# Adapter-conditioned gated MLP, grouped-query attention and top-4 mixture of experts

A Trainium2 kernel in raw Bass, and a series of changes to it. Each change is traced through the code, then its result is given.

The kernel runs five engine programs in one `nc.Block()`, ordered only by counting semaphores. Matmul operands are split into an F32R high part and a low part, and `product` issues three matmuls for each pair into PSUM. After the gated MLP, `attend` walks the eight 128-row tiles: the tensor engine scores tile t while it projects tile t + 1 and turns the head outputs of tile t - 1. The PSUM tensors `wide`, `ringT` and `ringA` are reused by successive stages, the reuse released by semaphores. Routing then runs in two groups of six and two tiles, and sixteen experts follow with double-buffered weights, their results accumulating in `wide` on top of the residual that `seed` puts there.

## The inputs

The reference program's inputs, by name, type and shape:

~~~text
x: float32 [32, 32, 256]
itok_B_0_7: int32 [32]
L0_cond_Wg: float32 [256, 1024]
L0_cond_Wu: float32 [256, 1024]
L0_cond_Wd: float32 [1024, 256]
L0_cond_Ag: float32 [8, 256, 16]
L0_cond_Bg: float32 [8, 16, 1024]
L0_cond_Au: float32 [8, 256, 16]
L0_cond_Bu: float32 [8, 16, 1024]
L0_cond_Ad: float32 [8, 1024, 16]
L0_cond_Bd: float32 [8, 16, 256]
L0_ffn_ln_w: float32 [256]
L0_ffn_ff_ln_w: float32 [256]
L0_ffn_wq: float32 [256, 2048]
L0_ffn_wk: float32 [256, 512]
L0_ffn_wv: float32 [256, 512]
L0_ffn_wo: float32 [2048, 256]
L0_ffn_wg: float32 [256, 16]
L0_ffn_w1: float32 [16, 256, 256]
L0_ffn_w3: float32 [16, 256, 256]
L0_ffn_w2: float32 [16, 256, 256]
~~~

## The kernel

This version passes the check below. Parts that the changes do not touch are left out, as marked.

~~~python
from contextlib import ExitStack
import numpy as np
import concourse.bass as bass
from concourse import mybir
ALU = mybir.AluOpType
ACT = mybir.ActivationFunctionType
F32 = mybir.dt.float32
F32R = mybir.dt.float32r
I32 = mybir.dt.int32
U32 = mybir.dt.uint32
AX = mybir.AxisListType
P = 128
SEQ = 32
D = 256
KD = D // P
T = 1024
NT = T // P
SPT = P // SEQ
GROUP = 512
NG = T // GROUP
TPG = GROUP // P
X_STEP, XA_STEP, ROWS_STEP = 2, 4, 12
ROUTE = (0, NT - 2, NT)
ROUTE_STEPS = 10
HID = 1024
MH = HID // P
NAD = 8
RANK = 16
HEADS, KVH, HD = 32, 8, 64
QPK = HEADS // KVH
KVP = KVH // 2
QKC = (HEADS + KVH) * HD // GROUP
NE, TOPK = 16, 4
EPS = 1e-5
SCALE = 1.0 / 8.0
WG, WU, BG, BU, WD, AD, MCOLS = 0, 256, 512, 640, 768, 1024, 1152
AG, AU, BD, HCOLS = 0, 256, 512, 768
QCHUNKS = (HEADS + 2 * KVH) * HD // GROUP
OCHUNKS = 4
ECOLS = 3 * KD * D
C_COS, C_SIN, C_MASK, C_LN, C_FF, C_EXP, C_EPS, CCOLS = 0, 64, 128, 384, 386, 388, 389, 390
def build(nc, x, seq_adapter, cond_head, cond_w, qkv_w, wo_w, gate_w, expert_w, norms, consts, out):
    with ExitStack() as ctx:
# ... lines 44 to 50 left out
        def pair(name, shape):
            return sb(name + "_hi", shape, F32R), sb(name + "_lo", shape, F32R)
        def sem(name):
            return ctx.enter_context(nc.semaphore(name))
        def ps(name, shape):
            return ctx.enter_context(nc.psum_tensor(name, shape, F32))
# ... lines 57 to 140 left out
        w_dram = nc.dram_tensor("moe_weights", (NE, NT, P), F32, kind="Internal").ap()
# ... lines 142 to 152 left out
        NCH = 1 + MH + QCHUNKS + OCHUNKS + 1
# ... lines 154 to 202 left out
        FIRST_QKV = len(chunks)
        chunks += [(qkv_w[:, c, :], qkvw_hi[:, c, :, :].rearrange("p k n -> p (k n)"),
                    qkvw_lo[:, c, :, :].rearrange("p k n -> p (k n)")) for c in range(QCHUNKS)]
        FIRST_WO = len(chunks)
# ... lines 207 to 214 left out
        def wait(eng, semaphore, value):
            if isinstance(value, int) and value <= 0:
                return
            eng.wait_ge(semaphore, value)
        def xT_bank(g, k):
            return gu[0][k] if g == 0 else wide[:, 3, :]
        def xa_bank(g, i):
            return gu[1][i] if g == 0 else wide[:, 3, :]
        def attn_bank(t):
            return wide[:, 3, D:2 * D] if isinstance(t, int) and t == 0 else ringT[:, 1, D:2 * D]
        def kl_bank(moe):
            return wide[:, 3 - (moe - (NT - 2)), :] if isinstance(moe, int) and moe >= NT - 2 else ringT[:, 1, :]
# ... lines 227 to 233 left out
        def o_turned(a, oT):
            return (oT[:, a * QPK:(a + 1) * QPK, :].rearrange("p g (s q) -> p g s q", s=SPT),
                    ringT[:, a % 2, :].rearrange("p (s g q) -> p g s q", s=SPT, g=QPK))
        def lo_part(lo, full, hi):
            return dict(out=lo, in0=full, in1=hi.bitcast(F32), op=ALU.subtract)
        block = ctx.enter_context(nc.Block())
        @block.sync
        def _(sp):
            def raw(n, src, cols):
                wait(sp, lo_done, n - 1)
                sp.dma_start(staging[:, n % 2, 0:cols], src).then_inc(raw_in[n % 2], 16)
# ... lines 245 to 255 left out
            def spread_v(t):
                sp.wait_ge(v_lo_done, t + 1)
                wait(sp, o_full, t)
                for src, dst in ((v_hi, v_blk_hi), (v_lo, v_blk_lo)):
                    for q in range(SPT):
                        row = slice(q * SEQ, (q + 1) * SEQ)
                        sp.dma_start(dst[row, :, q, :].bitcast(F32), src[row, :].bitcast(F32).rearrange("p (h d) -> p h d", d=HD)).then_inc(v_spread, 16)
            sp.wait_ge(blocks_zero, 2)
            spread_v(0)
            for n in range(FIRST_WO + 2, NCH):
# ... lines 266 to 292 left out
        def _(pool):
            def load_hi(n):
                pool.dma_start(chunks[n][1], chunks[n][0]).then_inc(hi_in[n], 16)
            for n in range(FIRST_QKV):
                load_hi(n)
                if n == 0:
                    pool.memset(ident[:, :], 0.0).then_inc(ident_zero, 1)
                    pool.iota(eidx[:, :], pattern=[[1, NE]], base=0, channel_multiplier=0).then_inc(eidx_done, 1)
                    pool.iota(part_id[:, :], pattern=[[0, 1]], base=0, channel_multiplier=1).then_inc(mask_step, 1)
                    pool.memset(cst[:, C_EXP:C_EXP + 1], -0.5).then_inc(powers_set, 1)
                    pool.memset(cst[:, C_EPS:C_EPS + 1], EPS).then_inc(powers_set, 1)
                    pool.wait_ge(ident_zero, 1)
                    pool.affine_select(out=ident[:, :], in_=ident[:, :], compare_op=ALU.not_equal, fill=1.0,
                                       base=0, pattern=[[-1, P]], channel_multiplier=1).then_inc(ident_done, 1)
            def split(n):
                _src, hi, lo = chunks[n]
# ... lines 309 to 327 left out
            def attention_rows(t):
                wait(pool, kl_full, t)
                pool.tensor_tensor(hrow[:, 1, :], resid[:, t, :], rstd1[:, bass.ds(t, 1)].broadcast_to([P, D]),
                                   ALU.mult).then_inc(h_ready, 1)
# ... lines 332 to 340 left out
            def shift(t):
                pool.wait_ge(zmax_done, t + 1)
                zv = z[:, :, :, :].rearrange("p a n k -> p (a n) k")
                pool.tensor_tensor(zv, zv, zmax[:, :].unsqueeze(2).broadcast_to([P, KVH * SPT, SEQ]),
                                   ALU.subtract).then_inc(z_shifted, 1)
            def moe_rows(t):
                pool.wait_ge(meansq2_done, t + 1)
                pool.tensor_tensor(shifted2[:, :], meansq2[:, :], cst[:, C_EPS:C_EPS + 1], ALU.add).then_inc(shifted2_done, 1)
                pool.wait_ge(shifted2_done, t + 1)
                pool.tensor_tensor(rstd2[:, :], shifted2[:, :], cst[:, C_EXP:C_EXP + 1], ALU.pow).then_inc(rstd2_done, 1)
                pool.wait_ge(rstd2_done, t + 1)
                if not (isinstance(t, int) and t == 0):
                    pool.wait_ge(kl_full, t + 4)
                pool.tensor_tensor(hrow[:, 0, :], resid[:, t, :], rstd2[:, 0:1].broadcast_to([P, D]),
                                   ALU.mult).then_inc(h2_ready, 1)
# ... lines 356 to 363 left out
            rope_add(0, 3)
            pool.memset(v_blk_lo[:, :, :, :].rearrange("p h s d -> p (h s d)").bitcast(F32), 0.0).then_inc(blocks_zero, 1)
            rope_add(0, 4)
            for n in range(FIRST_WO, FIRST_WO + OCHUNKS):
                load_hi(n)
            pool.wait_ge(rstd1_done, NG)
            def attend(t, moe=True, rows=True, attn=True):
                if rows:
                    attention_rows(t + 2)
                if moe:
                    moe_rows(t - 2)
                shift(t)
                if attn:
                    for c in range(QKC):
                        rope_add(t + 1, c)
            attend(0, moe=False)
            for n in range(FIRST_WO, NCH):
                split(n)
            attend(1, moe=False)
            attend(2)
            with pool.Fori(3, NT - 2) as t:
                attend(t)
            attend(NT - 2, rows=False)
            attend(NT - 1, rows=False, attn=False)
            def expert_load(e, b, first=False):
                if not first:
                    pool.wait_ge(m_used, 4 * (e - 1))
                pool.dma_start(ew_hi[:, b, :], expert_w[bass.ds(e, 1), :, :].rearrange("o p n -> (o p) n")
                               ).then_inc(ew_hi_in[b], 16)
            def expert_lo(e, b, i):
                pool.wait_ge(ew_hi_in[b], 16 * (i + 1))
                pool.wait_ge(ew_raw_in[b], 16 * (i + 1))
                pool.tensor_tensor(**lo_part(ew_lo[:, b, :], ew_raw[:, b, :], ew_hi[:, b, :])).then_inc(ew_lo_done, 1)
            def experts(i, first=False, last=False):
                for b in range(2):
                    e = i * 2 + b
                    if not (last and b == 1) and not (first and b == 0):
                        expert_load(e + 1, 1 - b)
                        expert_lo(e + 1, 1 - b, i + b)
            pool.wait_ge(v_full, NT)
            expert_load(0, 0, True)
            expert_lo(0, 0, 0)
            moe_rows(NT - 2)
            expert_load(1, 1, True)
            expert_lo(1, 1, 0)
            moe_rows(NT - 1)
            experts(0, first=True)
            with pool.Fori(1, NE // 2 - 1) as i:
                experts(i)
            experts(NE // 2 - 1, last=True)
        @block.scalar
        def _(act_e):
            def copy(out, in_, scale=None):
                if scale is None:
                    return act_e.activation(out, in_, ACT.Copy)
                return act_e.activation(out, in_, ACT.Copy, scale=scale)
            def x_hi(g, k):
                act_e.wait_ge(xT_full, KD * g + k + 1)
                copy(xT[g][0][:, k, :], xT_bank(g, k)).then_inc(xT_hi_done, 1)
            def xa_hi(g, i):
                act_e.wait_ge(xa_masked, 2 * g + i + 1)
                copy(xa_parts[g][0][:, i, :], xa[:, i, :]).then_inc(xa_hi_done, 1)
            def down_a_hi(g):
                act_e.wait_ge(da_masked, g + 1)
                copy(da_hi[:, :], xa[:, 1, :]).then_inc(da_hi_done, 1)
# ... lines 429 to 443 left out
            def kl_hi(moe, attn):
                if moe is not None:
                    for k in range(KD):
                        last = copy(h2T_hi[:, k, bass.ds(moe * P, P)], kl_bank(moe)[:, k * P:(k + 1) * P],
                                    cst[:, C_FF + k:C_FF + k + 1])
                    last.then_inc(h2T_hi_done, 1)
                if attn is not None:
                    for k in range(KD):
                        last = copy(hT_hi[:, k, :], attn_bank(attn)[:, k * P:(k + 1) * P],
                                    cst[:, C_LN + k:C_LN + k + 1])
                    last.then_inc(hT_hi_done, 1)
            def v_part(t):
                act_e.wait_ge(v_full, t + 1)
                wait(act_e, zsum_done, t)
                wait(act_e, v_spread, 16 * 2 * SPT * t)
                copy(v_hi[:, :], ringA[:, 1, :]).then_inc(v_hi_done, 1)
            def residual_square(t):
                act_e.wait_ge(x1_done, t + 1)
                wait(act_e, shifted2_done, t)
                act_e.wait_ge(meansq1_done, NT) if isinstance(t, int) and t == 0 else wait(act_e, meansq2_done, t)
                act_e.activation(hrow[:, 0, :], resid[:, t, :], ACT.Square, scale=D ** -0.5,
                                 accum_out=meansq2[:, :]).then_inc(meansq2_done, 1)
            def turned_hi(t):
                for c in range(QKC):
                    act_e.wait_ge(qkT_full, QKC * t + c + 1)
                    for dst, src in turned(c, 0, qT_hi):
                        last = copy(dst, src)
                    last.then_inc(qkT_hi_done, 1)
            def outputs_hi(t, a):
                act_e.wait_ge(oT_full, KVP * t + a + 1)
                copy(*o_turned(a, oT_hi)).then_inc(oT_hi_done, 1)
            def attend(t, before=True, attn=True, moe=True, rows=True):
                if moe:
                    residual_square(t - 2)
                if before:
                    outputs_hi(t - 1, 0)
                    outputs_hi(t - 1, 1)
                act_e.wait_ge(z_shifted, t + 1)
                zv = z[:, :, :, :].rearrange("p a n k -> p (a n k)")
                act_e.activation(zv, zv, ACT.Exp).then_inc(prob_done, 1)
                if before:
                    outputs_hi(t - 1, 2)
                    outputs_hi(t - 1, 3)
                for j in range(2):
                    act_e.wait_ge(pT_full, 2 * t + j + 1)
                    copy(pT_hi[:, j * 4:(j + 1) * 4, :].rearrange("p a n -> p (a n)"), ringT[:, j, :]).then_inc(pT_hi_done, 1)
                if attn:
                    v_part(t + 1)
                    turned_hi(t + 1)
                if rows or moe:
                    act_e.wait_ge(kl_full, t + 3)
                    kl_hi(t - 2 if moe else None, t + 2 if rows else None)
            for k in range(KD):
                x_hi(0, k)
            for i in range(2):
                xa_hi(0, i)
            for s in range(MH * NG):
                hidden(s)
                if X_STEP <= s < X_STEP + KD:
                    x_hi(1, s - X_STEP)
                elif XA_STEP <= s < XA_STEP + 2:
                    xa_hi(1, s - XA_STEP)
                elif s % MH == 0 and s > 0:
                    down_a_hi(s // MH - 1)
                elif s == MH + 1:
                    rows_out(0)
                elif s == ROWS_STEP:
                    act_e.wait_ge(cst_in, 32)
# ... lines 512 to 514 left out
            rows_out(1)
            act_e.wait_ge(meansq1_done, NT)
            v_part(0)
            act_e.wait_ge(kT_zero, 1)
            turned_hi(0)
            act_e.wait_ge(kl_full, 2)
            kl_hi(None, 1)
            attend(0, before=False, moe=False)
            attend(1, moe=False)
            attend(2)
            with act_e.Fori(3, NT - 2) as t:
                attend(t)
            attend(NT - 2, rows=False)
            attend(NT - 1, attn=False, rows=False)
            residual_square(NT - 2)
            for a in range(KVP):
                outputs_hi(NT - 1, a)
            act_e.wait_ge(kl_full, NT + 3)
            kl_hi(NT - 2, None)
            def route_exp(g):
                ts = slice(ROUTE[g], ROUTE[g + 1])
                act_e.wait_ge(route_step, ROUTE_STEPS * g + 2)
                act_e.activation(tope[:, ts, :].rearrange("p t k -> p (t k)"), gate[:, ts, :].rearrange("p t k -> p (t k)"),
                                 ACT.Exp).then_inc(top_exp, 1)
            route_exp(0)
            residual_square(NT - 1)
            act_e.wait_ge(kl_full, NT + 4)
            kl_hi(NT - 1, None)
            route_exp(1)
            act_e.wait_ge(wT_full, 1)
            copy(wT[:, :], wide[:, 3, 0:P]).then_inc(wT_done, 1)
            def experts(i):
                for b in range(2):
                    for s in range(4):
                        step = i * 8 + (4 * b + s)
                        act_e.wait_ge(m_full, step + 1)
                        wait(act_e, m_gated, step - 1)
                        act_e.activation(msilu[:, s % 2, :], gu[1 - s % 2][0], ACT.Silu).then_inc(m_silu, 1)
                        act_e.wait_ge(m_act, step + 1)
                        wait(act_e, m_used, step - 1)
                        copy(mact_hi[:, s % 2, :], mact[:, s % 2, :]).then_inc(m_hi, 1)
            experts(0)
            with act_e.Fori(1, NE // 2) as i:
                experts(i)
        @block.vector
        def _(dve):
            def first_split(n):
                _src, hi, lo = chunks[n]
                dve.wait_ge(raw_in[n], 16)
                dve.wait_ge(hi_in[n], 16)
                dve.tensor_tensor(**lo_part(lo, staging[:, n, 0:hi.shape[-1]], hi)).then_inc(lo_done, 1)
            def x_low(g, k):
                dve.wait_ge(xT_hi_done, KD * g + (KD if g == 0 else k + 1))
                dve.tensor_tensor(**lo_part(xT[g][1][:, k, :], xT_bank(g, k), xT[g][0][:, k, :])).then_inc(xT_lo_done, 1)
# ... lines 569 to 581 left out
            dve.wait_ge(mask_done, 4)
            dve.wait_ge(eidx_done, 1)
            dve.tensor_copy(eidx_f[:, :], eidx[:, :]).then_inc(eidx_f_done, 1)
            first_split(1)
            def masked(dst, g, src):
                picked = amask[:, g * TPG * SPT:(g + 1) * TPG * SPT].unsqueeze(2).broadcast_to([P, TPG * SPT, SEQ])
                return dve.tensor_tensor(dst.rearrange("p (s n) -> p s n", n=SEQ), src.rearrange("p (s n) -> p s n", n=SEQ),
                                         picked, ALU.mult)
            def xa_mask(g, i):
                dve.wait_ge(xa_full, 2 * g + i + 1)
                masked(xa[:, i, :], g, xa_bank(g, i)).then_inc(xa_masked, 1)
            def xa_low(g, i):
                dve.wait_ge(xa_hi_done, 2 * g + i + 1)
                dve.tensor_tensor(**lo_part(xa_parts[g][1][:, i, :], xa[:, i, :], xa_parts[g][0][:, i, :])).then_inc(xa_lo_done, 1)
            def down_a(g):
                dve.wait_ge(act_used, MH * (g + 1))
                wait(dve, meansq1_done, TPG * g)
                masked(xa[:, 1, :], g, wide[:, 2, :]).then_inc(da_masked, 1)
                dve.wait_ge(da_hi_done, g + 1)
                dve.tensor_tensor(**lo_part(da_lo[:, :], xa[:, 1, :], da_hi[:, :])).then_inc(da_lo_done, 1)
            def hidden(s):
                dve.wait_ge(silu_done, s + 1)
                dve.tensor_tensor(act[:, s % 2, :], silu_g[:, s % 2, :], gu[s % 2][1], ALU.mult).then_inc(act_done, 1)
                dve.wait_ge(act_hi_done, s + 1)
                dve.tensor_tensor(**lo_part(act_lo[:, s % 2, :], act[:, s % 2, :], act_hi[:, s % 2, :])).then_inc(act_lo_done, 1)
            def kl_lo(moe, attn):
                if moe is not None:
                    for k in range(KD):
                        last = dve.scalar_tensor_tensor(
# ... lines 611 to 613 left out
                    last.then_inc(h2T_lo_done, 1)
                if attn is not None:
                    for k in range(KD):
                        last = dve.scalar_tensor_tensor(
                            out=hT_lo[:, k, :], in0=attn_bank(attn)[:, k * P:(k + 1) * P],
                            scalar=cst[:, C_LN + k:C_LN + k + 1], in1=hT_hi[:, k, :].bitcast(F32),
                            op0=ALU.mult, op1=ALU.subtract)
                    last.then_inc(hT_lo_done, 1)
            def rope_products(t, c):
                dve.wait_ge(qk_full, QKC * t + c + 1)
                wait(dve, qk_roped, QKC * t + c - 1)
                heads = GROUP // HD
                src = ringA[:, c % 2, :].rearrange("p (h d) -> p h d", d=HD)
                for dst, col in ((qc, C_COS), (qs, C_SIN)):
                    table = cst[:, col:col + HD].unsqueeze(1).broadcast_to([P, heads, HD])
                    last = dve.tensor_tensor(dst[:, c % 2, :].rearrange("p (h d) -> p h d", d=HD), src, table, ALU.mult)
                last.then_inc(qk_read, 1)
            def v_low(t):
                dve.wait_ge(v_hi_done, t + 1)
                dve.tensor_tensor(**lo_part(v_lo[:, :], ringA[:, 1, :], v_hi[:, :])).then_inc(v_lo_done, 1)
            def residual(t):
                dve.wait_ge(y_full, t + 1)
                dve.tensor_tensor(resid[:, t, :], ringA[:, 0, 0:D], resid[:, t, :], ALU.add).then_inc(x1_done, 1)
            for i in range(2):
                xa_mask(0, i)
            for i in range(2):
                xa_low(0, i)
            for s in range(MH * NG):
                hidden(s)
                if X_STEP <= s < X_STEP + KD:
                    x_low(1, s - X_STEP)
                elif XA_STEP <= s < XA_STEP + 2:
                    xa_mask(1, s - XA_STEP)
                    xa_low(1, s - XA_STEP)
                elif s % MH == 0 and s > 0:
                    down_a(s // MH - 1)
                elif s == ROWS_STEP:
                    dve.wait_ge(cst_in, 32)
                    dve.wait_ge(hT_hi_done, 1)
                    kl_lo(None, 0)
            rope_products(0, 0)
            down_a(1)
            for c in range(1, QKC - 1):
                rope_products(0, c)
            dve.memset(v_blk_hi[:, :, :, :].rearrange("p h s d -> p (h s d)").bitcast(F32), 0.0).then_inc(blocks_zero, 1)
            rope_products(0, QKC - 1)
            def turned_low(t):
                for c in range(QKC):
                    dve.wait_ge(qkT_hi_done, QKC * t + c + 1)
                    for (hi, src), (lo, _src) in zip(turned(c, 0, qT_hi), turned(c, 1, qT_lo)):
                        last = dve.tensor_tensor(**lo_part(lo, src, hi))
                    last.then_inc(qkT_lo_done, 1)
            def rows_low(moe, attn):
                if moe is not None:
                    dve.wait_ge(h2T_hi_done, moe + 1)
                if attn is not None:
                    dve.wait_ge(hT_hi_done, attn + 1)
                kl_lo(moe, attn)
            def outputs_low(t, a):
                dve.wait_ge(oT_hi_done, KVP * t + a + 1)
                dve.tensor_tensor(**lo_part(o_turned(a, oT_lo)[0], o_turned(a, oT_hi)[1], o_turned(a, oT_hi)[0])
                                  ).then_inc(oT_lo_done, 1)
# ... lines 676 to 680 left out
            def mask_scores(t):
                dve.wait_ge(s_full, t + 1)
                dve.wait_ge(v_spread, 16 * 2 * SPT * (t + 1))
                mask = cst[:, C_MASK:C_MASK + 2 * P].unsqueeze(1).broadcast_to([P, KVP, 2 * P])
                zv = z[:, :, :, :].rearrange("p a n k -> p a (n k)")
                for part, more in ((0, mask), (1, zv)):
# ... lines 687 to 698 left out
            def norm(t):
                dve.wait_ge(o_full, t + 1)
                dve.wait_ge(zinv_done, t + 1)
                for a in range(KVP):
                    inv = zinv[:, a, :, :].unsqueeze(3).broadcast_to([P, 2, SPT, HD])
                    dve.tensor_tensor(o_rows[:, :, a, :].rearrange("p s (j d) -> p j s d", j=2),
                                      wide[:, a, :].rearrange("p (j s d) -> p j s d", j=2, s=SPT), inv, ALU.mult).then_inc(o_normed, 1)
            def attend(t, before=True, attn=True, moe=True, rows=True):
                mask_scores(t)
                if attn:
                    rope_products(t + 1, 0)
                if before:
                    outputs_low(t - 1, 0)
                    outputs_low(t - 1, 1)
                if attn:
                    rope_products(t + 1, 1)
                if before:
                    outputs_low(t - 1, 2)
                if attn:
                    rope_products(t + 1, 2)
                if before:
                    outputs_low(t - 1, 3)
                sums(t)
                probs_low(t, 0)
                probs_low(t, 1)
                if attn:
                    rope_products(t + 1, 3)
                    rope_products(t + 1, 4)
                norm(t)
                if attn:
                    v_low(t + 1)
                    turned_low(t + 1)
                if rows or moe:
                    rows_low(t - 2 if moe else None, t + 2 if rows else None)
                if before:
                    residual(t - 1)
            v_low(0)
            turned_low(0)
            rows_low(None, 1)
            attend(0, before=False, moe=False)
            attend(1, moe=False)
            attend(2)
            with dve.Fori(3, NT - 2) as t:
                attend(t)
            attend(NT - 2, rows=False)
            attend(NT - 1, attn=False, rows=False)
            for a in range(KVP):
                outputs_low(NT - 1, a)
            def route(g):
                ts, n = slice(ROUTE[g], ROUTE[g + 1]), ROUTE[g + 1] - ROUTE[g]
                done = ROUTE_STEPS * g
                dve.wait_ge(logit_full, g + 1)
                dve.tensor_copy(logit[:, ts, :].rearrange("p t e -> p (t e)"), ringA[:, 1, ROUTE[g] * NE:ROUTE[g + 1] * NE]
                                ).then_inc(logit_done, 1)
                dve.wait_ge(logit_done, g + 1)
                for t in range(ROUTE[g], ROUTE[g + 1]):
                    last = dve.max(top8[:, t, :], logit[:, t, :])
                last.then_inc(route_step, 1)
                dve.wait_ge(route_step, done + 1)
                dve.tensor_tensor(gate[:, ts, :], top8[:, ts, 0:TOPK], top8[:, ts, 0:1].broadcast_to([P, n, TOPK]),
                                  ALU.subtract).then_inc(route_step, 1)
                for t in range(ROUTE[g], ROUTE[g + 1]):
                    last = dve.max_index(topi[:, t, :], top8[:, t, :], logit[:, t, :])
                last.then_inc(route_step, 1)
                dve.wait_ge(route_step, done + 3)
                dve.tensor_copy(topi_f[:, ts, :], topi[:, ts, 0:TOPK]).then_inc(route_step, 1)
                dve.wait_ge(route_step, done + 4)
                hits = hit[:, ts, :, :].rearrange("p t k e -> p (t k) e")
                dve.tensor_tensor(hits, topi_f[:, ts, :].rearrange("p t k -> p (t k)").unsqueeze(2).broadcast_to([P, n * TOPK, NE]),
                                  eidx_f[:, :].unsqueeze(1).broadcast_to([P, n * TOPK, NE]), ALU.is_equal).then_inc(route_step, 1)
                dve.wait_ge(top_exp, g + 1)
                dve.tensor_reduce(gsum[:, ts], tope[:, ts, :], AX.X, ALU.add).then_inc(route_step, 1)
                dve.wait_ge(route_step, done + 6)
                dve.reciprocal(ginv[:, ts], gsum[:, ts]).then_inc(route_step, 1)
                dve.wait_ge(route_step, done + 7)
                dve.tensor_tensor(gate[:, ts, :], tope[:, ts, :], ginv[:, ts].unsqueeze(2).broadcast_to([P, n, TOPK]),
                                  ALU.mult).then_inc(route_step, 1)
                dve.wait_ge(route_step, done + 8)
                dve.tensor_tensor(hits, hits, gate[:, ts, :].rearrange("p t k -> p (t k)").unsqueeze(2).broadcast_to(
                    [P, n * TOPK, NE]), ALU.mult).then_inc(route_step, 1)
                dve.wait_ge(route_step, done + 9)
                dve.tensor_reduce(wtok[:, ts, :], hit[:, ts, :, :].rearrange("p t k e -> p t e k"), AX.X, ALU.add).then_inc(route_step, 1)
            dve.wait_ge(eidx_f_done, 1)
            rows_low(NT - 2, None)
# ... lines 783 to 786 left out
            def experts(i):
                for b in range(2):
                    for s in range(4):
                        step = i * 8 + (4 * b + s)
                        dve.wait_ge(m_silu, step + 1)
                        if s == 0:
                            dve.wait_ge(wbc_in[b], (i + 1) * 16)
                        n = s // 2
                        dve.tensor_tensor(mgated[:, s % 2, :], msilu[:, s % 2, :], wbc[:, b, n * GROUP:(n + 1) * GROUP],
                                          ALU.mult).then_inc(m_gated, 1)
                        dve.wait_ge(m_gated, step + 1)
                        dve.tensor_tensor(mact[:, s % 2, :], mgated[:, s % 2, :], gu[1 - s % 2][1], ALU.mult).then_inc(m_act, 1)
                        dve.wait_ge(m_hi, step + 1)
                        dve.tensor_tensor(**lo_part(mact_lo[:, s % 2, :], mact[:, s % 2, :], mact_hi[:, s % 2, :])).then_inc(m_lo, 1)
# ... lines 801 to 809 left out
        def _(pe):
            def product(out, st, mv, first, last):
                terms = ((st[0], mv[0]), (st[0], mv[1]), (st[1], mv[0]))
                for i, (a, b) in enumerate(terms):
                    mm = pe.matmul(out, a, b, start=first and i == 0, stop=last and i == 2, skip_group_check=True)
                return mm
# ... lines 816 to 861 left out
            def down_b(g):
# ... lines 863 to 867 left out
                mm.then_inc(c_full, 1)
            def rows_turned(moe, attn):
                if moe is not None:
                    pe.wait_ge(h2_ready, moe + 1)
                    for k in range(KD):
                        mm = pe.transpose(kl_bank(moe)[:, k * P:(k + 1) * P], hrow[:, 0, k * P:(k + 1) * P], ident[:, :])
                if attn is not None:
                    pe.wait_ge(h_ready, attn + 1)
                    for k in range(KD):
                        mm = pe.transpose(attn_bank(attn)[:, k * P:(k + 1) * P], hrow[:, 1, k * P:(k + 1) * P], ident[:, :])
                mm.then_inc(kl_full, 1)
            def project(t, c):
                if isinstance(t, int) and t == 0:
                    pe.wait_ge(lo_done, FIRST_QKV + c + 1)
                if c == 0:
                    pe.wait_ge(hT_lo_done, t + 1)
                    wait(pe, x1_done, t - 2)
                    if isinstance(t, int) and t == 0:
                        pe.wait_ge(act_done, MH * NG - 1)
# ... lines 887 to 905 left out
            def scores(t):
                if isinstance(t, int) and t == 0:
                    pe.wait_ge(meansq1_done, NT)
                wait(pe, o_normed, KVP * t)
                for a in range(KVP):
                    pe.wait_ge(qkT_lo_done, QKC * t + a + 2)
# ... lines 912 to 916 left out
                mm.then_inc(s_full, 1)
            def turn_p(t, j, before):
                if j == 0:
                    pe.wait_ge(prob_done, t + 1)
                if before:
                    pe.wait_ge(oT_lo_done, KVP * (t - 1) + 3 + j)
                elif j == 0:
                    pe.wait_ge(qkT_lo_done, QKC)
# ... lines 925 to 931 left out
            def heads_out(t):
# ... lines 933 to 939 left out
                mm.then_inc(o_full, 1)
            def turn_o(t, a):
                pe.wait_ge(o_normed, KVP * t + a + 1)
                if a < 2 and isinstance(t, int) and t == NT - 1:
                    pe.wait_ge(*((pT_lo_done, 2 * NT) if a == 0 else (h2T_lo_done, NT - 2)))
                elif a == 0:
                    pe.wait_ge(qkT_lo_done, QKC * (t + 2))
                elif a == 1:
                    if not isinstance(t, int) or t + 2 < NT:
                        pe.wait_ge(hT_lo_done, t + 3)
                    if isinstance(t, int):
                        wait(pe, h2T_lo_done, t - 1)
                else:
                    pe.wait_ge(oT_lo_done, KVP * t + a - 1)
                for s in range(SPT):
                    mm = pe.transpose(ringT[:, a % 2, s * P:(s + 1) * P], o_rows[:, s, a, :], ident[:, :])
                mm.then_inc(oT_full, 1)
            def attention_out(t, part, attn=True):
                if part == 0:
                    pe.wait_ge(oT_lo_done, KVP * (t + 1))
                    if isinstance(t, int) and t == 0:
                        pe.wait_ge(lo_done, FIRST_WO + OCHUNKS)
                    if attn:
                        pe.wait_ge(qk_read, QKC * (t + 3))
                    else:
                        pe.wait_ge(x1_done, t)
                for n in range(part * QPK, (part + 1) * QPK):
                    mm = product(ringA[:, 0, 0:D], (oT_hi[:, n, :], oT_lo[:, n, :]), (wo_hi[:, n, :], wo_lo[:, n, :]),
                                 n == 0, n == KVP * QPK - 1)
                if part == KVP - 1:
                    mm.then_inc(y_full, 1)
# ... lines 971 to 999 left out
            rows_turned(None, 1)
            def logits(tiles, last=False):
                for t in tiles:
                    pe.wait_ge(h2T_lo_done, t + 1)
                    for k in range(KD):
                        tok = slice(t * P, (t + 1) * P)
                        mm = product(ringA[:, 1, t * NE:(t + 1) * NE], (h2T_hi[:, k, tok], h2T_lo[:, k, tok]),
                                     (wg_hi[:, k, :], wg_lo[:, k, :]), k == 0, k == KD - 1)
                if last:
                    mm.then_inc(logit_full, 1)
            def attend(t, before=True, attn=True, moe=True, rows=True):
                scores(t)
                if attn:
                    project(t + 1, 0)
                if before:
                    turn_o(t - 1, 0)
                    turn_o(t - 1, 1)
                if attn:
                    project(t + 1, 1)
                if before:
                    turn_o(t - 1, 2)
                if attn:
                    project(t + 1, 2)
                if before:
                    turn_o(t - 1, 3)
                if attn:
                    project(t + 1, 3)
                else:
                    pe.wait_ge(lo_done, NCH)
                    pe.wait_ge(v_lo_done, NT)
                    logits(range(NT - 3))
                turn_p(t, 0, before)
                turn_p(t, 1, before)
                if attn:
                    project(t + 1, 4)
                heads_out(t)
                if attn:
                    project(t + 1, QKC)
                for c in range(QKC):
                    if before and c < KVP - 1:
                        attention_out(t - 1, c, attn)
                    if attn:
                        turn_qk(t + 1, c)
                if attn:
                    pe.wait_ge(qkT_lo_done, QKC * (t + 1) + 4)
                elif moe:
                    pe.wait_ge(pT_lo_done, 2 * (t + 1))
                if rows or moe:
                    rows_turned(t - 2 if moe else None, t + 2 if rows else None)
                if before:
                    attention_out(t - 1, KVP - 1, attn)
            attend(0, before=False, moe=False)
            attend(1, moe=False)
            attend(2)
            with pe.Fori(3, NT - 2) as t:
                attend(t)
            attend(NT - 2, rows=False)
            attend(NT - 1, attn=False, rows=False)
            def gate_up_e(e, b, n, j):
                step = e * 4 + (2 * n + j)
                if n == 0 and j == 0:
                    pe.wait_ge(ew_lo_done, e + 1)
                wait(pe, m_act, step - 1)
                if isinstance(e, int) and step == 1:
                    pe.wait_ge(logit_done, 2)
                for i in range(2):
                    for k in range(KD):
                        c = (i * KD + k) * D + j * P
                        tok = slice(n * GROUP, (n + 1) * GROUP)
                        mm = product(gu[1 - j][i], (ew_hi[:, b, c:c + P], ew_lo[:, b, c:c + P]),
                                     (h2T_hi[:, k, tok], h2T_lo[:, k, tok]), k == 0, k == KD - 1)
                mm.then_inc(m_full, 1)
            def down_e(e, b, n, j, last=False):
                pe.wait_ge(m_lo, e * 4 + (2 * n + j + 1))
                c = (2 * KD + j) * D
                for i in range(TPG):
                    tile = n * TPG + i
                    tok = slice(i * P, (i + 1) * P)
                    mm = product(wide[:, tile // 2, (tile % 2) * D:(tile % 2 + 1) * D], (mact_hi[:, j, tok], mact_lo[:, j, tok]),
                                 (ew_hi[:, b, c:c + D], ew_lo[:, b, c:c + D]), False, last)
                mm.then_inc(m_used, 1)
            def seed(tiles):
                for tile in tiles:
                    pe.matmul(wide[:, tile // 2, (tile % 2) * D:(tile % 2 + 1) * D], ident[:, :], resid[:, tile, :],
                              start=tile % 2 == 0, stop=False, skip_group_check=True)
            STEPS = [(b, n, j) for b in range(2) for n in range(2) for j in range(2)]
            turn_o(NT - 1, 0)
            turn_o(NT - 1, 1)
            logits([NT - 3], True)
            turn_o(NT - 1, 2)
            turn_o(NT - 1, 3)
            pe.wait_ge(x1_done, 4)
            seed(range(4))
            rows_turned(NT - 2, None)
            for a in range(KVP):
                attention_out(NT - 1, a, False)
            pe.wait_ge(logit_done, 1)
            logits([NT - 2])
            gate_up_e(0, 0, 0, 0)
            rows_turned(NT - 1, None)
            logits([NT - 1], True)
            pe.wait_ge(x1_done, NT)
            seed(range(4, NT - 2))
            gate_up_e(0, *STEPS[1])
            pe.wait_ge(route_step, ROUTE_STEPS * 2)
            pe.transpose(wide[:, 3, 0:P], wtok[:, :, :].rearrange("p t e -> p (t e)"), ident[:, :]).then_inc(wT_full, 1)
            pe.wait_ge(wT_done, 1)
            seed(range(NT - 2, NT))
            def experts(i, last=False):
                for s, (b, n, j) in enumerate(STEPS):
                    if s + 2 < len(STEPS):
                        b2, n2, j2 = STEPS[s + 2]
                        gate_up_e(i * 2 + b2, b2, n2, j2)
                    elif not last:
                        gate_up_e(i * 2 + 2, *STEPS[s + 2 - len(STEPS)])
                    down_e(i * 2 + b, b, n, j, last and b == 1)
            experts(0)
            with pe.Fori(1, NE // 2 - 1) as i:
                experts(i)
            experts(NE // 2 - 1, last=True)
            pe.wait_ge(m_used, 4 * NE)
            pe.nop().then_inc(acc_full, 1)
_INPUTS = ["x", "seq_adapter", "cond_head", "cond_w", "qkv_w", "wo_w", "gate_w", "expert_w", "norms", "consts"]
def lay_out(inputs):
    def ktiles(w):
        return w.reshape(-1, P, w.shape[-1]).transpose(1, 0, 2)
    i = {k: np.asarray(v) for k, v in inputs.items()}
    def adapters(w):
        return w.transpose(1, 0, 2).reshape(w.shape[1], NAD * RANK)
    ag, au, ad = (ktiles(adapters(i["L0_cond_A" + c])) for c in "gud")
    bg, bu, bd = (i["L0_cond_B" + c].reshape(NAD * RANK, -1) for c in "gud")
    wg, wu, wd = (ktiles(i["L0_cond_W" + c]) for c in "gud")
    head = np.concatenate([ag.reshape(P, -1), au.reshape(P, -1), bd], 1)
    def hid(w):
        return w.reshape(P, KD, MH, P).transpose(0, 2, 1, 3).reshape(P, MH, KD * P)
    cond = np.concatenate([hid(wg), hid(wu), bg.reshape(P, MH, P), bu.reshape(P, MH, P), wd, ad], 2)
    q = ktiles(i["L0_ffn_wq"]).reshape(P, KD, KVP, 2, QPK, HD).transpose(0, 1, 2, 4, 3, 5).reshape(P, KD, KVP, GROUP)
    k, v = (ktiles(i["L0_ffn_w" + c])[:, :, None, :] for c in "kv")
    qkv = np.concatenate([k, q, v], 2).transpose(0, 2, 1, 3).reshape(P, QCHUNKS, KD * GROUP)
    wo = i["L0_ffn_wo"].reshape(KVP, 2, QPK, HD, D).transpose(1, 3, 0, 2, 4).reshape(P, KVP * QPK, D)
    gate = ktiles(i["L0_ffn_wg"]).reshape(P, KD * NE)
    ew = np.stack([i["L0_ffn_" + n].reshape(NE, KD, P, D) for n in ("w1", "w3", "w2")], 1)
    ew = ew.transpose(0, 3, 1, 2, 4).reshape(NE, P, ECOLS)
    norms = np.concatenate([i["L0_ffn_ln_w"].reshape(KD, P).T, i["L0_ffn_ff_ln_w"].reshape(KD, P).T], 1)
    half = HD // 2
# ... lines 1145 to 1147 left out
    rope = np.tile(np.concatenate([cos, cos, sin, -sin], 1), (SPT, 1))
    pos = np.arange(P) % SEQ
    mask = np.tile(np.where(np.arange(SEQ)[None, :] <= pos[:, None], 0.0, -1e30), (1, 2 * SPT)).astype(np.float32)
# ... lines 1151 to 1154 left out
def kernel(**inputs):
# ... lines 1156 to 1159 left out
    args = [nc.dram_tensor(f"in_{n}", laid[n].shape, mybir.dt.from_np(laid[n].dtype), kind="ExternalInput").ap() for n in _INPUTS]
    out = nc.dram_tensor("out_0", inputs["x"].shape, F32, kind="ExternalOutput").ap()
# ... lines 1162 to 1165 left out
~~~

## The check

Each version is built for the chip and then run in the instruction-level simulator with its race detector on. The run must end, and the outputs must be finite and agree with the reference within bounds. A version can fail by a data race (a PSUM bank conflict among them), a semaphore race, a deadlock, NaN or inf, wrong values, a read of memory that it has not written, or a refusal by the build. The simulator fills memory that was never written with NaN and refuses most reads of bytes that still belong to an earlier tile.

## Change 1, to the kernel above

~~~diff
--- before.py
+++ after.py
@@ -1093,7 +1093,6 @@
             rows_turned(NT - 2, None)
             for a in range(KVP):
                 attention_out(NT - 1, a, False)
-            pe.wait_ge(logit_done, 1)
             logits([NT - 2])
             gate_up_e(0, 0, 0, 0)
             rows_turned(NT - 1, None)
~~~

The change removes the tensor engine's wait for `logit_done` to reach 1 before `logits([NT - 2])`. Two things are to be checked: whether the copy from `ringA[:, 1, :]` into `logit` in `route(0)` is over before `logits([NT - 2])` writes that bank, and whether the `h2T_lo_done` wait inside `logits` gives every order that `logits([NT - 2])` needs.

`route(0)` waits for `logit_full` at 1, raised by `logits([NT - 3], True)`, and its `tensor_copy` then reads columns 0 to 95 of `ringA[:, 1, :]`. `logits([NT - 2])` writes columns 96 to 111 of that row, whose 512 fp32 columns fill one 2 KiB bank. Between the two calls the tensor engine waits for `oT_lo_done` up to 32, `x1_done` up to 7, `o_normed` up to 32 and `h2_ready` at 7. The vector work behind these, `outputs_low(NT - 1, a)`, `residual(6)` and `norm(7)`, stands ahead of `def route(g)`, so none of them covers the copy.

The wait inside `logits([NT - 2])` is `h2T_lo_done` at 7, raised by `rows_low(NT - 2, None)`. The stretch from `def route(g)` to that call is printed whole and calls no `route`, so the copy is issued behind this increment. The wait makes `h2T_lo` ready and says nothing of the copy.

Both accesses span 128 partitions. The Trainium skill's PSUM page forbids two engines in one bank and quadrant at once, even at disjoint columns. The matmul write and the vector read are unordered.

Verdict: it fails with a data race.

Result: the version failed with a data race.

~~~text
PsumBankConflict: PSUM bank conflict (core 0): PE WRITE(ringA) and the earlier DVE READ(ringA) both use PSUM bank 1, partitions 0-31, and nothing orders them: the earlier instruction is DVE instruction #350 and engine PE is only synchronized with DVE instructions through #349. Two engines may not access one 2048-byte PSUM bank within the same 32-partition quadrant at the same time, reads included and whether or not their bytes overlap (here partitions 0-127 on DVE and 0-127 on PE): the bank is one single-ported RAM per partition and the hardware does not arbitrate. On trn2 the NEFF runs to completion and NRT reports TRAINIUM_NC_ERROR_TYPE_PSUM_COLLISION (NRT_EXEC_COMPLETED_WITH_ERR, code 1004), a colliding read can return corrupted data and a colliding Activation or DVE write is mostly dropped; measured for every pairing of a PE write, an Activation read or write and a DVE read or write in one block, clean across quadrants and across banks. Order the two with a semaphore wait, or put them on different banks. (neuron-cc's scheduler fences such pairs, in a pass concourse does not run; Tile serializes the accesses to each PSUM bank.)
[cut]
~~~

## Change 2, to the kernel above

~~~diff
--- before.py
+++ after.py
@@ -628,6 +628,8 @@
                     table = cst[:, col:col + HD].unsqueeze(1).broadcast_to([P, heads, HD])
                     last = dve.tensor_tensor(dst[:, c % 2, :].rearrange("p (h d) -> p h d", d=HD), src, table, ALU.mult)
                 last.then_inc(qk_read, 1)
+            def zero_blocks(blk):
+                dve.memset(blk[:, :, :, :].rearrange("p h s d -> p (h s d)").bitcast(F32), 0.0).then_inc(blocks_zero, 1)
             def v_low(t):
                 dve.wait_ge(v_hi_done, t + 1)
                 dve.tensor_tensor(**lo_part(v_lo[:, :], ringA[:, 1, :], v_hi[:, :])).then_inc(v_lo_done, 1)
@@ -655,7 +657,7 @@
             down_a(1)
             for c in range(1, QKC - 1):
                 rope_products(0, c)
-            dve.memset(v_blk_hi[:, :, :, :].rearrange("p h s d -> p (h s d)").bitcast(F32), 0.0).then_inc(blocks_zero, 1)
+            zero_blocks(v_blk_hi)
             rope_products(0, QKC - 1)
             def turned_low(t):
                 for c in range(QKC):
@@ -735,6 +737,7 @@
             v_low(0)
             turned_low(0)
             rows_low(None, 1)
+            zero_blocks(v_blk_lo)
             attend(0, before=False, moe=False)
             attend(1, moe=False)
             attend(2)
~~~

The change puts the vector engine's zeroing of `v_blk_hi` into a helper, `zero_blocks`, and also calls that helper on `v_blk_lo` just before `attend(0)`. Two things are to be checked: whether `sp.wait_ge(blocks_zero, 2)` holds `spread_v(0)` until every zeroing of both blocks is over, and whether `v_blk_lo` holds the spread values of `v_lo` when `heads_out(0)` reads it.

`blocks_zero` now gets three increments: GpSimd's memset of `v_blk_lo`, the vector engine's zeroing of `v_blk_hi`, and the new zeroing of `v_blk_lo`. The wait `sp.wait_ge(blocks_zero, 2)` still asks for two, and the first two memsets supply them. `spread_v(0)` needs `v_lo_done` at 1 besides, which `v_low(0)` raises. On the vector queue `v_low(0)`, `turned_low(0)` and `rows_low(None, 1)` all precede the new memset, so the sync engine's DMAs into `v_blk_lo` can be in flight when that memset starts.

`spread_v(0)` issues eight DMAs, four into `v_blk_hi` and then four into `v_blk_lo`, raising `v_spread` to 128. `mask_scores(0)` waits for 128, but it stands behind the memset on the vector queue. The waits inside those three calls are on `v_hi_done`, `qkT_hi_done` and `hT_hi_done`, all raised by scalar-engine copies that have not waited for `v_spread`.

The memset writes all of `v_blk_lo` with no wait on `v_spread`. Where it lands after a DMA, zeros replace the spread `v_lo` values that `heads_out(0)` is to read. Two unordered writes of `v_blk_lo` are a data race.

Verdict: it fails with a data race.

Result: the version failed with a data race.

~~~text
RaceCondition: Single-core race (core 0)
WRITE(v_blk_lo_100) without proper synchronization with prior op WRITE(v_blk_lo_100) that updates v_spread to 80, but this WRITE only waited on v_spread >= 0. The prior op is SDMA packets on HWDGE queue of SP (qSPDynamicHW) engines 0,1,2,3,4,5,6,7,8,9,10,11,12,13,14,15 (#26 on engine 0).
Prior Instruction I-185 :  SP DMACopy out=[dt.float32@v_blk_lo_100_set:[[2048, 32], [256, 8], [1, 64]]] in=[dt.float32@v_lo_111_set:[[512, 32], [64, 8], [1, 64]]] queue=qSPDynamicHW mode=Copy oob_is_err=True cce_op=AluOpType.bypass single_packet=False ant_dge_precooked=False  update:S[v_spread]+=16
Current Instruction I-1391 : DVE Memset out=[dt.float32@v_blk_lo_100_set:[[2048, 128], [1, 2048]]] mode=Const constant=0  update:S[blocks_zero]++1
~~~

## Change 3, to the kernel above

~~~diff
--- before.py
+++ after.py
@@ -481,9 +481,6 @@
                 act_e.wait_ge(z_shifted, t + 1)
                 zv = z[:, :, :, :].rearrange("p a n k -> p (a n k)")
                 act_e.activation(zv, zv, ACT.Exp).then_inc(prob_done, 1)
-                if before:
-                    outputs_hi(t - 1, 2)
-                    outputs_hi(t - 1, 3)
                 for j in range(2):
                     act_e.wait_ge(pT_full, 2 * t + j + 1)
                     copy(pT_hi[:, j * 4:(j + 1) * 4, :].rearrange("p a n -> p (a n)"), ringT[:, j, :]).then_inc(pT_hi_done, 1)
@@ -493,6 +490,8 @@
                 if rows or moe:
                     act_e.wait_ge(kl_full, t + 3)
                     kl_hi(t - 2 if moe else None, t + 2 if rows else None)
+                outputs_hi(t, 0)
+                outputs_hi(t, 1)
             for k in range(KD):
                 x_hi(0, k)
             for i in range(2):
@@ -527,8 +526,8 @@
             attend(NT - 2, rows=False)
             attend(NT - 1, attn=False, rows=False)
             residual_square(NT - 2)
-            for a in range(KVP):
-                outputs_hi(NT - 1, a)
+            outputs_hi(NT - 1, 2)
+            outputs_hi(NT - 1, 3)
             act_e.wait_ge(kl_full, NT + 3)
             kl_hi(NT - 2, None)
             def route_exp(g):
~~~

The change drops `outputs_hi(t - 1, 2)` and `outputs_hi(t - 1, 3)` from the scalar engine's `attend`, adds slices 0 and 1 of tile t at its end, and keeps slices 2 and 3 after the last tile. Two things are to be checked: whether `turn_o` can raise `oT_full` while `attend(t)` waits there, and whether each slice of `oT_hi` is copied before `outputs_low` reads it.

At the end of `attend(0)` the scalar engine waits for `oT_full` at 1 and 2. It has already issued `turned_hi(1)` and `kl_hi(None, 2)`, which feed `qkT_lo_done` 10 and `hT_lo_done` 3. Those, with `o_normed`, are what `turn_o(0, 0)` and `turn_o(0, 1)` await, so `oT_full` can rise there.

The two lines under `if before:` at the head of `attend` stay. Slice 0 of tile 0 is therefore copied at the end of `attend(0)` and again at the head of `attend(1)`. The second copy waits only for `oT_full` at 1, long met; the wait between them, `oT_full` at 2, follows `turn_o(0, 1)`, which awaits nothing from the first copy. The Trainium skill's ScalarE page says back-to-back ACTIVATEs overlap, so queue order does not complete the first. Two writes of the same bytes of `oT_hi` are unordered.

If the second copy reads `ringT[:, 0, :]` before `turn_o(0, 2)` overwrites it, the two copies alone would leave equal bytes on a chip. A second fault does harm: the repeat raises `oT_hi_done` to 3, which admits `outputs_low(0, 2)` with slice 2 never copied. The repeated copy must run first to cause it, so the double write is met first.

Verdict: it fails with a data race.

Result: the version failed with a data race.

~~~text
RaceCondition: Single-core race (core 0)
WRITE(oT_hi_115) without proper synchronization with prior op WRITE(oT_hi_115) which is Activation instruction #82, but this WRITE is only synchronized with Activation instructions through #81.
Prior Instruction I-860 : ACT Activation wait:S[oT_full]>=1 out=[dt.float32r@oT_hi_115_set:[[2048, 128], [1, 512]]] in=[dt.float32@ringT_set:[[1024, 128], [32, 4], [128, 4], [1, 32]], 0, 1, 0] func=ActivationFunctionType.Copy  update:S[oT_hi_done]++1
Current Instruction I-864 : ACT Activation wait:S[oT_full]>=1 out=[dt.float32r@oT_hi_115_set:[[2048, 128], [1, 512]]] in=[dt.float32@ringT_set:[[1024, 128], [32, 4], [128, 4], [1, 32]], 0, 1, 0] func=ActivationFunctionType.Copy  update:S[oT_hi_done]++1
~~~

## Change 4, to the kernel above

~~~diff
--- before.py
+++ after.py
@@ -385,7 +385,9 @@
                 attend(t)
             attend(NT - 2, rows=False)
             attend(NT - 1, rows=False, attn=False)
-            def expert_load(e, b, first=False):
+            moe_rows(NT - 2)
+            moe_rows(NT - 1)
+            def expert_split(e, b, first=False):
                 if not first:
                     pool.wait_ge(m_used, 4 * (e - 1))
                 pool.dma_start(ew_hi[:, b, :], expert_w[bass.ds(e, 1), :, :].rearrange("o p n -> (o p) n")
@@ -397,16 +399,13 @@
             def experts(i, first=False, last=False):
                 for b in range(2):
                     e = i * 2 + b
-                    if not (last and b == 1) and not (first and b == 0):
-                        expert_load(e + 1, 1 - b)
+                    if not (last and b == 1):
+                        expert_split(e + 1, 1 - b, first and b == 0)
                         expert_lo(e + 1, 1 - b, i + b)
             pool.wait_ge(v_full, NT)
-            expert_load(0, 0, True)
+            pool.iota(eidx[:, :], pattern=[[1, NE]], base=0, channel_multiplier=0).then_inc(eidx_done, 1)
+            expert_split(0, 0, True)
             expert_lo(0, 0, 0)
-            moe_rows(NT - 2)
-            expert_load(1, 1, True)
-            expert_lo(1, 1, 0)
-            moe_rows(NT - 1)
             experts(0, first=True)
             with pool.Fori(1, NE // 2 - 1) as i:
                 experts(i)
~~~

The change runs the last two `moe_rows` before the expert loads, renames `expert_load`, loads expert 1 inside `experts(0, first=True)`, and repeats the `iota` into `eidx`. Two things are to be checked: whether the second `iota` is ordered after the vector engine's copy of `eidx` into `eidx_f`, and whether `moe_rows(NT - 1)` can finish before `ew_lo_done` releases `gate_up_e(0, 0, 0, 0)`.

The vector engine copies `eidx` after `eidx_done` reaches 1 and raises `eidx_f_done`. The second `iota` stands behind `moe_rows(NT - 1)`, which waits for `meansq2_done` at 8. That increment is `residual_square(NT - 1)`, queued on the scalar engine behind `route_exp(0)`, which waits for `route_step` at 2. `route(0)` raises it, and `dve.wait_ge(eidx_f_done, 1)` directly follows the definition of `route`, so the copy is over before the rewrite.

`expert_lo(0, 0, 0)`, which raises `ew_lo_done` to 1, now follows `moe_rows(NT - 1)`. That needs `kl_full` at 11, from `rows_turned(NT - 2, None)`, whose `h2_ready` at 7 comes from `moe_rows(NT - 2)`. It also needs `x1_done` at 8, hence `y_full` at 8 from `attention_out(NT - 1, 3, False)`, and `route(0)`, fed by `logits([NT - 3], True)`. All three tensor calls precede `gate_up_e(0, 0, 0, 0)`, so no circle forms.

`expert_split(1, 1, True)` fills the second buffer, which no expert has used yet, and `expert_lo(1, 1, 0)` waits for both its loads at 16. `expert_split(2, 0, False)` waits for `m_used` at 4, all four `down_e` steps of expert 0, before overwriting the first.

Verdict: it passes the check.

Result: the version passed the check.
